# A change to a kernel

A Trainium2 kernel in raw Bass. Each change is traced through the code before it is run; then its result is given, and at the end why.

## The inputs

From the reference program:

~~~python
kernel_name = 'mk_audio_tower_d1_tok_audfeat768_r4_4eade9'
~~~

The reference program's inputs, by name, type and shape:

~~~text
x: float32 [128, 125, 192]
L0_tok_gamma: float32 [192]
L0_tok_beta: float32 [192]
L0_tok_w: float32 [192]
L0_tok_b: float32 [1]
L0_attn_w_qkv: float32 [192, 2304]
L0_attn_w_out: float32 [768, 192]
L0_attn_b_out: float32 [192]
L0_ffn_shared_gate: float32 [192, 384]
L0_ffn_shared_up: float32 [192, 384]
L0_ffn_shared_down: float32 [384, 192]
L0_ffn_routed_gate: float32 [3, 192, 384]
L0_ffn_routed_up: float32 [3, 192, 384]
L0_ffn_routed_down: float32 [3, 384, 192]
L0_ffn_router_w: float32 [192, 3]
L0_ffn_routing_bias: float32 [3]
~~~

## The kernel

This version passes the check below. Parts that the changes do not touch are left out, as marked.

~~~python
from contextlib import ExitStack
import concourse.bass as bass
from concourse import mybir
ALU = mybir.AluOpType
ACT = mybir.ActivationFunctionType
F32 = mybir.dt.float32
F32R = mybir.dt.float32r
F16 = mybir.dt.float16
I16 = mybir.dt.int16
U32 = mybir.dt.uint32
AX_X = mybir.AxisListType.X
LN_EPS = 1e-5
HEADS = 12
DH = 64
TOPK = 2
class Group:
    def __init__(self, reg, off=0):
        self.reg, self.off = reg, off
# ... lines 19 to 25 left out
def wait(eng, sem, g, per, k):
    v = g.count(per, k)
    if not isinstance(v, int) or v > 0:
        eng.wait_ge(sem, v)
def wait_apart(eng, sem, g, per, k, passed):
    wait(eng, sem, g, per, k)
    eng.sem_inc(passed, 1)
def audio_tower_kernel(nc, x, gamma, beta, tok_w, tok_b, w_qkv, w_out, b_out, sh_gate, sh_up, sh_down,
                       rt_gate, rt_up, rt_down, router_w, routing_bias, out):
    B, N, D = x.shape
    KEEP = int(N * 0.7)
    GB = 4
    NG = B // GB
    TOK = GB * KEEP
    NT = 3
    TT = TOK // NT
    D1 = 128
    D2 = D - D1
    INNER = HEADS * DH
    E = rt_gate.shape[0]
    NE = E + 1
    I = sh_gate.shape[1]
    IC = I // 128
# ... lines 49 to 59 stand in the diff
    PIECE = 768
    NPQ = 3 * INNER // PIECE
    NPW = WC // PIECE
    PIECES = [2, 0, 1] + list(range(NPQ, NPW))
    SCALE = DH ** -0.5
    assert TOK % NT == 0 and TOK <= 512 and NE * IC == UNITS and 2 * I == PIECE and E == 3 and TOPK == 2
    PAIRS = [(b, t) for b in range(GB) for t in range(NT)
             if b * KEEP < (t + 1) * TT and (b + 1) * KEEP > t * TT]
    NP = len(PAIRS)
    with ExitStack() as ctx:
        def sb(name, shape, dt=F32):
            return ctx.enter_context(nc.sbuf_tensor(name, shape, dt))
        def sem(name):
            return ctx.enter_context(nc.semaphore(name))
# ... lines 74 to 78 left out
        ident = sb("ident", [128, 128])
# ... lines 80 to 99 left out
        mask = sb("mask", [N, NP, TT], F16)
        h = sb("h", [TT, NT, D])
        hb = sb("hb", [TT, NT, D])
        h2 = sb("h2", [TT, NT, D])
        acc = sb("acc", [TT, NT, D])
        xn = sb("xn", [TT, NT, D])
        xs = sb("xs", [TT, NT, 3 * 128], F32R)
        lst = sb("lst", [TT, NT, 6])
        lmv = sb("lmv", [TT, NT, 2])
        lrs = sb("lrs", [TT, NT])
        xT = sb("xT", [128, 3, TOK], F32R)
# ... lines 111 to 127 stand in the diff
            "p (r a n) -> p r a n", r=2, a=2)
        spare = hT[:, :, :].rearrange("p c n -> p (c n)")[:, 4 * PIECE:4 * PIECE + 2 * D]
        wrow, brow = spare[:, 0:D], spare[:, D:2 * D]
        z = sb("z", [TT, NT, E])
        rjunk = sb("rjunk", [TT, E, D])
# ... lines 133 to 138 left out
        cw = sb("cw", [TT, NT, E])
        ps = ctx.enter_context(nc.psum_tensor("ps", [128, 8, 512], F32))
        GU0 = 4
# ... lines 142 to 152 stand in the diff
        S = {n: sem("s_" + n) for n in names}
        def bank(k, parts, cols):
# ... lines 155 to 160 stand in the diff
            wait(eng, S["prj_d"], g, len(DVE_OUT), d)
# ... lines 162 to 167 stand in the diff
            def bcast(dst, src, done):
                sp.dma_start(dst, src.partition_broadcast(128)).then_inc(S[done], 16)
            def load_x(g):
                v = g.index()
                src = x[v * GB:v * GB + GB] if isinstance(v, int) else x[bass.ds(v * GB, GB), :, :]
                sp.dma_start(xt[:, :, :], src.rearrange("b n d -> n b d")).then_inc(S["ld_x"], 16)
            def load_piece(k):
                if k >= 2:
                    if k - 2 < NPQ:
                        sp.wait_ge(S["w_los_d"], k - 1)
                    else:
                        sp.wait_ge(S["w_los_p"], k - 1 - NPQ)
                if k < NPQ:
                    c = PIECES[k]
                    parts = [(w_qkv[:, PIECE * c:PIECE * (c + 1)], 0, PIECE)]
                else:
                    e = k - NPQ
                    gt, up = (sh_gate, sh_up) if e == 0 else (rt_gate[e - 1], rt_up[e - 1])
                    parts = [(gt, 0, I), (up, I, 2 * I)]
                for w, a, b in parts:
                    sp.dma_start(stage[:, k % 2, 0, a:b], w[0:D1, :]).then_inc(S[f"ld_w{k % 2}"], 16)
                    sp.dma_start(stage[0:D2, k % 2, 1, a:b], w[D1:D, :]).then_inc(S[f"ld_w{k % 2}"], 16)
                    sp.dma_start(stage[D2:2 * D2, k % 2, 1, a:b], w[D1:D, :]).then_inc(S[f"ld_w{k % 2}"], 16)
            def store(g):
                wait_apart(sp, S["comb"], g, CS, CS, S["passed_s"])
                v = g.index()
                flat = out.rearrange("b k d -> (b k) d")
# ... lines 195 to 206 stand in the diff
            bcast(wrow, tok_w, "ld_const")
            bcast(brow, beta, "ld_const")
            sp.dma_start(score0[:, 1:2], tok_b.partition_broadcast(128)).then_inc(S["ld_const"], 16)
# ... lines 210 to 213 left out
            sp.dma_start(rjunk[:, :, :].rearrange("q e d -> q (e d)"),
                         router_w.rearrange("d e -> (d e)").partition_broadcast(TT)).then_inc(S["ld_bias"], 16)
            for k in range(2, NPQ):
                load_piece(k)
            sp.dma_start(w_o[:, :, :], w_out.rearrange("(c p) d -> p c d", p=128)).then_inc(S["ld_small"], 16)
            sp.dma_start(w_down[:, 0, :, :], sh_down.rearrange("(c p) d -> p c d", p=128)).then_inc(S["ld_small"], 16)
# ... lines 220 to 222 left out
            sp.wait_ge(S["f_dot"], GB)
# ... lines 224 to 228 left out
            def step(g, ffn, nxt, nxt2):
                if nxt2:
                    wait_apart(sp, S["f_dot"], g + 1, GB, GB, S["passed_s"])
# ... lines 232 to 234 left out
                if nxt:
# ... lines 236 to 238 left out
            with sp.Fori(2, NG - 2) as i:
# ... lines 240 to 243 left out
            sp.wait_ge(S["st_out"], 16 * NG)
        @block.tensor
        def _(pe):
# ... lines 247 to 253 stand in the diff
                last.then_inc(S["f_bc"], 1)
            def select(g):
                wait(pe, S["f_mask"], g, GB, GB)
                for t in range(NT):
                    mine = [n for n, (b, u) in enumerate(PAIRS) if u == t]
                    for n in mine:
                        last = mm(ps[0:TT, 3, 4 * t:4 * t + 1], mask[:, n, :], token[:, PAIRS[n][0]:PAIRS[n][0] + 1],
                                  start=(n == mine[0]), stop=(n == mine[-1]))
                last.then_inc(S["f_sel"], 1)
            def to_features(banks, done):
                for k in range(3):
                    for t in range(NT):
                        last = mm(ps[:, banks[k], t * TT:(t + 1) * TT], xs[:, t, 128 * k:128 * (k + 1)].bitcast(F32),
                                  ident[0:TT, 0:TT], start=True, stop=True, is_transpose=True)
                    last.then_inc(done, 1)
# ... lines 269 to 279 stand in the diff
                for n in range(NPR):
                    bk = GU0 + n % 4
                    if n < 4:
                        wait(pe, S["comb"], g + -2, CS, CS)
                    else:
                        m = n - 4
                        if m in DVE_OUT:
# ... lines 287 to 298 stand in the diff
                        dst = bank(bk, TT, VH)
                    for k, (hl, wc, xk) in enumerate(TERMS):
                        w = half[hl]
                        if n >= NV:
                            last = mm(dst, w[:, wc, 128 * c:128 * (c + 1)], xT[:, xk, :], start=(k == 0), stop=(k == 4))
                        else:
                            c0 = 2 * INNER + VH * f
                            last = mm(dst, xT[:, xk, TT * t:TT * (t + 1)], w[:, wc, c0:c0 + VH],
                                      start=(k == 0), stop=(k == 4))
                    last.then_inc(S["prj"], 1)
                    if n == 5 and rows is not None:
                        rank_rows(rows)
# ... lines 311 to 329 stand in the diff
                    last = mm(ps[0:KEEP, 2, k * KEEP:(k + 1) * KEEP], p[:, u % 2, k, :], ident[0:KEEP, 0:KEEP],
                              start=True, stop=True, is_transpose=True)
                last.then_inc(S["t_pe"], 1)
            def weigh_v(g, u, ranked=False):
                wait(pe, S["pte"], g, UNITS, u + 1)
                if u == 0:
# ... lines 336 to 345 stand in the diff
                if c == 0:
                    wait(pe, S["yev_a"], g, 2, 2)
                    wait(pe, S["yev_d"], g, 1, 1)
                    if g.reg is None and g.off == 0:
                        pe.wait_ge(S["w_his"], NPW)
                        pe.wait_ge(S["w_los_p"], NPW - NPQ)
                if c == 0 and projected:
                    copied(pe, g + 1, NPR - 1)
                if c == 0 and not projected:
                    wait(pe, S["comb"], g, CS, 0)
                if c >= 2:
                    wait(pe, S["hts"], g, HC, c - 1)
                e, ic = divmod(c, IC)
                for up in range(2):
                    dst = bank(GU0 + 2 * (c % 2) + up, 128, TOK)
                    c0 = 3 * INNER + e * 2 * I + up * I + 128 * ic
                    for k, (hl, wc, xk) in enumerate(TERMS):
# ... lines 363 to 373 stand in the diff
                    for c in range(IC):
                        ex = 2 * pair + e
# ... lines 376 to 400 stand in the diff
                        last.then_inc(S["wo_pe"], 1)
# ... lines 402 to 407 stand in the diff
                    if attn and s < UNITS:
                        scores(g, s)
                    if nxt and s == 0:
                        select(g + 1)
                    if ffn and s >= 1:
# ... lines 413 to 415 left out
                    if attn and s >= 2:
                        weigh_v(g, s - 2, nxt)
                if ffn:
                    down(g + -1, 0)
                if attn:
# ... lines 421 to 433 stand in the diff
                    project(g + 1, g + 2 if nxt2 else None, g)
                elif attn:
                    experts_to_features(g)
# ... lines 437 to 450 left out
        def _(act):
            af = nc.scalar.activation
            def split_weights(k):
# ... lines 454 to 456 left out
                af(w_hi[:, :, PIECE * c:PIECE * (c + 1)], stage[:, k % 2, :, :], ACT.Copy).then_inc(S["w_his"], 1)
            def high_part_tokens(g):
                wait(act, S["x_norm"], g, 1, 1)
                wait(act, S["yt_pe"], g + -1, 3, 0)
                af(xs[:, :, 0:D], xn[:, :, :], ACT.Copy).then_inc(S["x_hi"], 1)
            def high_part_experts(g, nxt):
                wait(act, S["y_norm"], g, 1, 1)
                if nxt:
                    wait(act, S["xt_pe"], g + 1, 3, 3)
                af(xs[:, :, 0:D], xn[:, :, :], ACT.Copy).then_inc(S["y_hi"], 1)
            def centre(g):
                wait(act, S["f_negmu"], g, 1, 1)
                wait(act, S["f_dot"], g, GB, 0)
                for b in range(GB):
                    af(xc[:, b, :], xt[:, b, :], ACT.Identity, bias=neg_mean[:, b:b + 1]).then_inc(S["f_xc"], 1)
            def features(dst, k, bk, src, g, done):
                wait(act, src, g, 3, k + 1)
                af(dst[:, k, :], bank(bk, 128, TOK), ACT.Copy).then_inc(done, 1)
# ... lines 475 to 489 stand in the diff
                    wait(act, S["pv_pe"], g, UNITS, u - 1)
                af(pT[:, u % 2, :, :], bank(2, KEEP, HU * KEEP).rearrange("q (a n) -> q a n", a=HU),
                   ACT.Copy).then_inc(S["pte"], 1)
            def tanh_gate(g, c):
                wait(act, S["gate_pe"], g, HC, c + 1)
                if c >= 2:
# ... lines 496 to 503 stand in the diff
            def step(g, ffn, nxt, nxt2, attn=True):
                for s in range(UNITS + 1):
                    if ffn and s >= 1:
                        tanh_gate(g + -1, s - 1)
                    if attn and s < UNITS:
# ... lines 509 to 526 stand in the diff
                    for n in ACT_OUT[0:5]:
                        projected(g + 1, n)
                if attn:
                    high_part_experts(g, nxt)
                if nxt:
                    for n in ACT_OUT[5:11]:
                        projected(g + 1, n)
                if attn:
                    features(yT, 0, 2, S["yt_pe"], g, S["yev_a"])
                    features(yT, 2, 1, S["yt_pe"], g, S["yev_a"])
                if nxt:
# ... lines 538 to 542 left out
            split_weights(0)
            centre(first)
            for k in range(1, NPQ):
# ... lines 546 to 553 stand in the diff
            step(first + 1, True, True, True)
            with act.Fori(2, NG - 2) as i:
                step(Group(i), True, True, True)
# ... lines 557 to 560 left out
        def _(dve):
            v = nc.vector
            def split_low(k):
                dve.wait_ge(S["w_his"], k + 1)
                c = PIECES[k]
                v.tensor_tensor(w_lo[:, :, PIECE * c:PIECE * (c + 1)], stage[:, k % 2, :, :],
                                w_hi[:, :, PIECE * c:PIECE * (c + 1)].bitcast(F32), ALU.subtract).then_inc(S["w_los_d"], 1)
# ... lines 568 to 588 left out
            def rank(g, b):
# ... lines 590 to 593 left out
                v.tensor_scalar(junk[:, 0, :], row, s, None, ALU.is_gt, ALU.add,
                                accum_out=rk[:, 0, b:b + 1]).then_inc(S["f_rank"], 1)
# ... lines 596 to 598 left out
            def masks(g):
# ... lines 600 to 607 left out
                for b in range(GB):
                    mine = [n for n, (c, t) in enumerate(PAIRS) if c == b]
# ... lines 610 to 612 left out
            def kept_numbers(g):
                wait(dve, S["f_sel"], g, 1, 1)
                wait(dve, S["f_row"], g, 1, 1)
                wait(dve, S["ld_h"], g, 16 * NT, 0)
                v.tensor_tensor(idx[:, :], ps[0:TT, 3, 0:4 * NT].rearrange("q (t c) -> q t c", c=4)[:, :, 0], row0[:, :],
                                ALU.add).then_inc(S["f_idx"], 1)
                wait(dve, S["f_idx"], g, 1, 1)
                v.tensor_scalar(row0[:, :], row0[:, :], float(GB * N), None, ALU.add).then_inc(S["f_row"], 1)
            def ln_stats(src, g, k):
                for t in range(NT):
                    v.bn_stats(lst[:, t, :], src[:, t, :]).then_inc(S[k + "_bn"], 1)
                wait_apart(dve, S[k + "_bn"], g, NT, NT, S["passed_d"])
                for t in range(NT):
                    v.bn_aggr(lmv[:, t, :], lst[:, t, :]).then_inc(S[k + "_aggr"], 1)
            def normalise(src, g, k, other, split):
                wait(dve, S[k + "_rstd"], g, 1, 1)
                wait(dve, S[other + "_hi"], split, 1, 1)
                wait(dve, S[other + "_lo"], split, 1, 1)
                for t in range(NT):
                    last = v.tensor_scalar(xn[:, t, :], src[:, t, :], lmv[:, t, 0:1], lrs[:, t:t + 1],
                                           ALU.subtract, ALU.mult)
                last.then_inc(S[k + "_norm"], 1)
            def features(dst, bk, src, g, done):
                wait(dve, src, g, 3, 2)
                v.tensor_copy(dst[:, 1, :], bank(bk, 128, TOK)).then_inc(done, 1)
# ... lines 638 to 672 stand in the diff
                v.scalar_tensor_tensor(out=t, in0=t, scalar=1.0, in1=bank(GU0 + 2 * (c % 2), 128, TOK), op0=ALU.add,
                                       op1=ALU.mult).then_inc(S["silus"], 1)
            def hidden(g, c):
                wait(dve, S["silus"], g, HC, c + 1)
                wait(dve, S["up_pe"], g, HC, c + 1)
                v.scalar_tensor_tensor(out=hT[:, c, :], in0=th[:, c % 2, :], scalar=0.5,
# ... lines 679 to 688 stand in the diff
                wait(dve, S["dn_pe"], g, 2 * NT, n + 1)
# ... lines 690 to 715 stand in the diff
                    wait(dve, S["y_norm"], g, 1, 1)
                for e in range(E):
                    n = t * E + e
                    wait(dve, S["rdot"], g, E * NT, n - E + 1)
                    v.tensor_tensor_reduce(out=rjunk[:, e, :], in0=xn[:, t, :], in1=w_router[0:TT, e, :], scale=1.0,
                                           scalar=0.0, op0=ALU.mult, op1=ALU.add,
                                           accum_out=z[:, t, e:e + 1]).then_inc(S["rdot"], 1)
            def router_logits(g):
                wait(dve, S["rdot"], g, E * NT, E * NT)
                v.tensor_tensor(z[:, :, :], z[:, :, :], bias_r[0:TT, :].unsqueeze(1).to_broadcast([TT, NT, E]),
                                ALU.add).then_inc(S["rz"], 1)
            def router_probs(g):
                wait(dve, S["rexp"], g, 1, 1)
                v.tensor_scalar(ez[:, :, :], ez[:, :, :], 1.0, None, ALU.add).then_inc(S["rone"], 1)
                wait(dve, S["rone"], g, 1, 1)
                v.reciprocal(pr[:, :, :], ez[:, :, :]).then_inc(S["rprob"], 1)
            def router_share(g):
                wait(dve, S["rkeep"], g, 4, 4)
                v.reciprocal(rden[:, :], den[:, :, 1]).then_inc(S["rden_s"], 1)
            def step(g, ffn, nxt, nxt2, attn=True):
                for s in range(UNITS + 1):
                    if attn and s == 1 and (g.reg is not None or g.off > 0):
                        router_probs(g + -1)
                    if attn and s == 4 and (g.reg is not None or g.off > 0):
                        router_share(g + -1)
# ... lines 741 to 800 stand in the diff
                if nxt:
                    projected(g + 1, 3)
                if attn:
                    normalise(h2, g, "y", "x", g + 1 if nxt else g)
                    router_dots(g, 0)
                    router_dots(g, 1)
                if nxt:
# ... lines 808 to 831 left out
            v.tensor_tensor(score0[:, 0:1], score0[:, 0:1], score0[:, 1:2], ALU.add).then_inc(S["c_s0"], 1)
# ... lines 833 to 841 left out
            split_low(0)
            score_dots(first)
            split_low(1)
            dve.wait_ge(S["c_mask"], 2 + NP + 1)
# ... lines 846 to 848 left out
            v.memset(row0[:, :], 0.0).then_inc(S["f_row"], 1)
            kept_numbers(first)
            for k in range(2, NPQ):
                split_low(k)
            dve.wait_ge(S["ld_h"], 16 * NT)
# ... lines 854 to 860 stand in the diff
                if n == 11:
                    for b in range(GB):
                        rank(first + 1, b)
# ... lines 864 to 872 left out
        def _(pool):
            q = nc.gpsimd
            q.memset(ident[:, :], 0.0).then_inc(S["c_ident"], 1)
# ... lines 876 to 890 left out
            def score_rstd(g):
                wait(pool, S["f_aggr"], g, GB, GB)
                wait(pool, S["f_scale"], g, 1, 0)
                q.tensor_tensor(rstd[:, :], mv[:, :, 1], eps[0:N, 0:GB], ALU.add).then_inc(S["f_eps"], 1)
                wait(pool, S["f_eps"], g, 1, 1)
                q.tensor_tensor(rstd[:, :], rstd[:, :], neg_half[0:N, 0:GB], ALU.pow).then_inc(S["f_rstd"], 1)
            def ln_rstd(g, k):
                wait(pool, S[k + "_aggr"], g, NT, NT)
                q.tensor_tensor(lrs[:, :], lmv[:, :, 1], eps[0:TT, 0:NT], ALU.add).then_inc(S[k + "_eps"], 1)
                wait(pool, S[k + "_eps"], g, 1, 1)
                q.tensor_tensor(lrs[:, :], lrs[:, :], neg_half[0:TT, 0:NT], ALU.pow).then_inc(S[k + "_rstd"], 1)
            def low_part(g, k):
                wait(pool, S[k + "_hi"], g, 1, 1)
                q.tensor_tensor(xs[:, :, D:D + D2], xn[:, :, D1:D], xs[:, :, D1:D].bitcast(F32), ALU.subtract)
                q.tensor_tensor(xs[:, :, 2 * 128:3 * 128], xn[:, :, 0:D1], xs[:, :, 0:D1].bitcast(F32),
                                ALU.subtract).then_inc(S[k + "_lo"], 1)
            def gather(g):
                wait(pool, S["f_idx"], g, 1, 1)
                wait(pool, S["hbs"], g, 1, 0)
                wait_apart(pool, S["x_norm"], g, 1, 0, S["passed_p"])
# ... lines 911 to 919 stand in the diff
                q.tensor_tensor(hb[:, :, :], h[:, :, :], bias_o[0:TT, :].unsqueeze(1).to_broadcast([TT, NT, D]),
                                ALU.add).then_inc(S["hbs"], 1)
            def router_pick(g):
                wait(pool, S["rprob"], g, 1, 1)
                wait(pool, S["comb"], g, CS, 0)
                p0, p1, p2 = (pr[:, :, e] for e in range(E))
                q.tensor_tensor(cmp[:, :, 0], p0, p1, ALU.subtract)
                q.tensor_tensor(cmp[:, :, 1], p0, p2, ALU.subtract)
                q.tensor_tensor(cmp[:, :, 2], p1, p2, ALU.subtract).then_inc(S["rcmp"], 1)
                wait_apart(pool, S["rcmp"], g, 4, 1, S["passed_p"])
                q.tensor_scalar(cmp[:, :, 0:3], cmp[:, :, 0:3], 0.0, None, ALU.is_ge).then_inc(S["rcmp"], 1)
                wait_apart(pool, S["rcmp"], g, 4, 2, S["passed_p"])
                q.tensor_scalar(cmp[:, :, 3:6], cmp[:, :, 0:3], -1.0, 1.0, ALU.mult, ALU.add).then_inc(S["rcmp"], 1)
# ... lines 933 to 935 left out
                q.tensor_tensor(keep[:, :, 2], cmp[:, :, 1], cmp[:, :, 2], ALU.mult).then_inc(S["rcmp"], 1)
                wait_apart(pool, S["rcmp"], g, 4, 4, S["passed_p"])
                q.tensor_scalar(keep[:, :, :], keep[:, :, :], -1.0, 1.0, ALU.mult, ALU.add).then_inc(S["rkeep"], 1)
                wait(pool, S["rkeep"], g, 4, 1)
                q.tensor_tensor(keep[:, :, :], keep[:, :, :], pr[:, :, :], ALU.mult).then_inc(S["rkeep"], 1)
                wait(pool, S["rkeep"], g, 4, 2)
                q.tensor_tensor(den[:, :, 0], keep[:, :, 0], keep[:, :, 1], ALU.add).then_inc(S["rkeep"], 1)
                wait(pool, S["rkeep"], g, 4, 3)
                q.tensor_tensor(den[:, :, 1], den[:, :, 0], keep[:, :, 2], ALU.add).then_inc(S["rkeep"], 1)
                wait(pool, S["rden_s"], g, 1, 1)
                q.tensor_tensor(cw[:, :, :], keep[:, :, :], rden[:, :].unsqueeze(2).to_broadcast([TT, NT, E]),
                                ALU.mult).then_inc(S["cws"], 1)
            def split_low(k):
                pool.wait_ge(S["w_his"], k + 1)
                c = PIECES[k]
                q.tensor_tensor(w_lo[:, :, PIECE * c:PIECE * (c + 1)], stage[:, k % 2, :, :],
                                w_hi[:, :, PIECE * c:PIECE * (c + 1)].bitcast(F32), ALU.subtract).then_inc(S["w_los_p"], 1)
            def step(g, ffn, nxt, nxt2, attn=True):
                if nxt:
                    gather(g + 1)
# ... lines 956 to 967 stand in the diff
                    ln_rstd(g, "y")
                if nxt:
                    residual_bias(g + 1)
                if attn:
                    low_part(g, "y")
            first = Group(None)
# ... lines 974 to 980 stand in the diff
            residual_bias(first)
            step(first, False, True, True)
# ... lines 983 to 1009 left out
~~~

## The check

Each version is built for the chip and then run in the instruction-level simulator with its race detector on. The run must end, and the outputs must be finite and agree with the reference within bounds. A version can fail by a data race, a semaphore race, a deadlock, NaN or inf, wrong values, a read of memory that it has not written, or a refusal by the build. The simulator fills memory that was never written with NaN and refuses most reads of bytes that still belong to an earlier tile. The race detector takes semaphore waits and drains, with what follows from them, as order. Queue order serves between TensorE's matmuls and transposes, except in the row-tile case below; on another engine it does not order a compute instruction's write after an earlier compute instruction's read, whatever the distance. It also counts as data races, when nothing orders them, two engines on one PSUM bank and 32-partition quadrant, reads included; two matmuls from different row tiles of one tiling mode into one bank and quadrant; and two Pool instructions in which different Q7 cores both read or both write the same 16 partitions, the cores being counted from each operand's start partition. A wait on an engine's compute instruction covers its earlier compute instructions. Most reads of SBUF or PSUM bytes last written under another tensor's name are refused, padding included.

## Change 1, to the kernel above

~~~diff
--- before.py
+++ after.py
@@ -49,11 +49,9 @@
     HC = NE * IC
     QK = 2 * INNER // 128
     OC = INNER // 128
-    HU = 4
-    UNITS = GB * HEADS // HU
-    PH = HEADS // 2
+    HU = GB
+    UNITS = HEADS
     VH = INNER // 2
-    VW = DH + 1
     NV = 2 * NT
     NPR = NV + QK
     WC = 3 * INNER + NE * 2 * I
@@ -111,17 +109,14 @@
         yT = sb("yT", [128, 3, TOK], F32R)
         qk = sb("qk", [128, QK, TOK])
         oT = qk[:, 0:OC, :]
-        v1 = sb("v1", [KEEP, GB, HEADS, VW])
-        def pairs_of(u):
-            return [divmod(HU * (u // 2) + i, PH) for i in range(HU)]
+        v1 = sb("v1", [KEEP, GB, INNER])
+        vt = sb("vt", [TT, NT, INNER])
         p = sb("p", [KEEP, 2, HU, KEEP])
         pT = sb("pT", [KEEP, 2, HU, KEEP])
         mx = sb("mx", [KEEP, 2, HU])
+        nmx = sb("nmx", [KEEP, 2, HU])
+        psum = sb("psum", [KEEP, 2, HU])
         rsum = sb("rsum", [KEEP, 2, HU])
-        o_v = sb("o_v", [128, GB * PH * 2 * DH])
-        o = o_v[0:KEEP, :].rearrange("q (n d) -> q n d", d=2 * DH)
-        vt = o_v[0:TT, 0:NT * HEADS * VW].rearrange("q (t n) -> q t n", t=NT)
-        vth = o_v[0:TT, 0:NT * HEADS * VW].rearrange("q (t a d) -> q t a d", t=NT, a=HEADS)
         hT = sb("hT", [128, HC, TOK])
         th = sb("th", [128, 2, TOK])
         stage = hT[:, :, :].rearrange("p c n -> p (c n)")[:, 0:4 * PIECE].rearrange(
@@ -142,11 +137,11 @@
         names = """ld_const ld_bias ld_w0 ld_w1 ld_x st_out ld_small
             c_ident c_mask c_ones c_neg c_gw c_bw c_s0 c_rw w_his w_los_d w_los_p
             f_bn f_aggr f_negmu f_eps f_rstd f_xc f_dot f_scale f_score f_bc f_rank f_rk f_mask
-            f_sel f_row f_idx ld_h ld_v v_ones hbs
+            f_sel f_row f_idx ld_h ld_v hbs
             x_bn x_aggr x_eps x_rstd x_norm x_hi x_lo
             y_bn y_aggr y_eps y_rstd y_norm y_hi y_lo
             xt_pe xev_a xev_d prj prj_a prj_d
-            s_pe smax ssub sexp t_pe pte pv_pe orec onm ot_pe oev_a oev_d wo_pe h2s
+            s_pe smax snmx sexp srec pnm t_pe pte pv_pe oev_a oev_d wo_pe h2s
             yt_pe yev_a yev_d gate_pe up_pe tanhs silus hts dn_pe comb
             passed_d passed_p passed_s
             rdot rz rexp rone rprob rcmp rkeep rden_s cws""".split()
@@ -155,6 +150,9 @@
             return ps[0:parts, k, 0:cols]
         DVE_OUT = [n for n in range(NPR) if n % 4 == 3]
         ACT_OUT = [n for n in range(NPR) if n % 4 != 3]
+        def qk_chunk(n):
+            c, k = divmod(n - NV, 2)
+            return OC * k + c
         def copied(eng, g, n):
             d, a = sum(m <= n for m in DVE_OUT), sum(m <= n for m in ACT_OUT)
             wait(eng, S["prj_a"], g, len(ACT_OUT), a)
@@ -162,6 +160,8 @@
         TERMS = [("lo", 0, 0), ("hi", 0, 2), ("lo", 1, 1), ("hi", 1, 1), ("hi", 0, 0)]
         half = {"hi": w_hi, "lo": w_lo}
         CS = 4 * NT
+        def tile_and_pair(n):
+            return [(0, 0), (1, 0), (0, 1), (1, 1), (2, 0), (2, 1)][n]
         block = ctx.enter_context(nc.Block())
         @block.sync
         def _(sp):
@@ -195,12 +195,11 @@
                 dst = flat[v * TOK:(v + 1) * TOK] if isinstance(v, int) else flat[bass.ds(v * TOK, TOK), :]
                 sp.dma_start(dst.rearrange("(t q) d -> q t d", t=NT), acc[:, :, :]).then_inc(S["st_out"], 16)
             def align_v(g):
-                wait_apart(sp, S["v_ones"], g, 1, 1, S["passed_s"])
                 wait_apart(sp, S["prj_a"], g, len(ACT_OUT), sum(n < NV for n in ACT_OUT), S["passed_s"])
                 wait_apart(sp, S["prj_d"], g, len(DVE_OUT), sum(n < NV for n in DVE_OUT), S["passed_s"])
                 for b, t in PAIRS:
                     lo, hi = max(b * KEEP, t * TT), min((b + 1) * KEEP, (t + 1) * TT)
-                    sp.dma_start(v1[lo - b * KEEP:hi - b * KEEP, b, :, :].rearrange("q a d -> q (a d)"),
+                    sp.dma_start(v1[lo - b * KEEP:hi - b * KEEP, b, :],
                                  vt[lo - t * TT:hi - t * TT, t, :]).then_inc(S["ld_v"], 16)
             load_x(Group(None))
             bcast(gw[:, :], gamma, "ld_const")
@@ -247,7 +246,7 @@
             mm = nc.tensor.matmul
             def rank_rows(g):
                 wait(pe, S["f_score"], g, 1, 1)
-                wait(pe, S["xev_d"], g + -1, 1, 1)
+                wait(pe, S["h2s"], g + -2, 2, 2)
                 for b in range(GB):
                     last = mm(ps[0:N, 3, b * N:(b + 1) * N], score[:, 2, b:b + 1].to_broadcast([N, N]),
                               ident[0:N, 0:N], start=True, stop=True, is_transpose=True)
@@ -269,11 +268,9 @@
             def tokens_to_features(g):
                 wait(pe, S["x_hi"], g, 1, 1)
                 wait(pe, S["x_lo"], g, 1, 1)
+                wait(pe, S["sexp"], g, HU * UNITS, 0)
                 wait(pe, S["pte"], g, UNITS, 0)
-                wait(pe, S["onm"], g, UNITS, 0)
-                wait(pe, S["oev_a"], g, OC // 2, 0)
-                wait(pe, S["f_idx"], g, 1, 1)
-                to_features((2, 3, 0), S["xt_pe"])
+                to_features((0, 1, 2), S["xt_pe"])
             def project(g, rows, experts):
                 wait(pe, S["xev_a"], g, 2, 2)
                 wait(pe, S["xev_d"], g, 1, 1)
@@ -287,12 +284,12 @@
                             wait(pe, S["prj_d"], g, len(DVE_OUT), DVE_OUT.index(m) + 1)
                         else:
                             wait(pe, S["prj_a"], g, len(ACT_OUT), ACT_OUT.index(m) + 1)
-                    if g.reg is None and g.off == 0 and (n == 0 or n >= NV and (n - NV) % (PIECE // 128) == 0):
-                        k = 1 if n == 0 else 2 + (n - NV) // (PIECE // 128)
+                    if g.reg is None and g.off == 0 and n in (0, NV, NV + 1):
+                        k = 1 if n == 0 else 2 + n - NV
                         pe.wait_ge(S["w_his"], k)
                         pe.wait_ge(S["w_los_d"], k)
                     if n >= NV:
-                        c = n - NV
+                        c = qk_chunk(n)
                         dst = bank(bk, 128, TOK)
                     else:
                         t, f = divmod(n, 2)
@@ -311,19 +308,20 @@
                     if n == 13 and experts is not None:
                         experts_to_features(experts)
             def scores(g, u):
+                c, r = u // 2, DH * (u % 2)
+                if u % 2 == 0:
+                    copied(pe, g, NV + 2 * c + 1)
                 if u == 0:
-                    copied(pe, g, NPR - 1)
                     wait(pe, S["yev_d"], g + -1, 1, 1)
                     wait(pe, S["yev_a"], g + -1, 2, 2)
                 if u >= 2:
-                    wait(pe, S["ssub"], g, UNITS, u - 1)
-                r = DH * (u % 2)
-                for i, (b, c) in enumerate(pairs_of(u)):
-                    last = mm(ps[0:KEEP, u % 2, i * KEEP:(i + 1) * KEEP], qk[r:r + DH, c, KEEP * b:KEEP * (b + 1)],
-                              qk[r:r + DH, QK // 2 + c, KEEP * b:KEEP * (b + 1)], start=True, stop=True)
+                    wait(pe, S["sexp"], g, HU * UNITS, HU * (u - 1))
+                for b in range(GB):
+                    last = mm(ps[0:KEEP, u % 2, b * KEEP:(b + 1) * KEEP], qk[r:r + DH, c, KEEP * b:KEEP * (b + 1)],
+                              qk[r:r + DH, OC + c, KEEP * b:KEEP * (b + 1)], start=True, stop=True)
                 last.then_inc(S["s_pe"], 1)
             def transpose_p(g, u):
-                wait(pe, S["sexp"], g, UNITS, u + 1)
+                wait(pe, S["pnm"], g, UNITS, u + 1)
                 if u > 0:
                     wait(pe, S["pte"], g, UNITS, u)
                 for k in range(HU):
@@ -336,10 +334,11 @@
                     wait(pe, S["ld_v"], g, 16 * NP, 16 * NP)
                 if u == 0 and ranked:
                     wait(pe, S["f_idx"], g + 1, 1, 1)
-                if u > 0:
-                    wait(pe, S["onm"], g, UNITS, u)
-                for i, (b, c) in enumerate(pairs_of(u)):
-                    last = mm(ps[0:KEEP, 3, i * VW:(i + 1) * VW], pT[:, u % 2, i, :], v1[:, b, 2 * c + u % 2, :],
+                c, r = u // 2, DH * (u % 2)
+                if u % 2 == 0 and c > 0:
+                    wait(pe, S["oev_d" if c % 2 else "oev_a"], g, OC // 2, (c + 1) // 2)
+                for b in range(GB):
+                    last = mm(ps[r:r + DH, 3, b * KEEP:(b + 1) * KEEP], v1[:, b, DH * u:DH * (u + 1)], pT[:, u % 2, b, :],
                               start=True, stop=True)
                 last.then_inc(S["pv_pe"], 1)
             def gate_up(g, c, projected):
@@ -363,11 +362,13 @@
                         last = mm(dst, half[hl][:, wc, c0:c0 + 128], yT[:, xk, :], start=(k == 0), stop=(k == 4))
                     last.then_inc(S["up_pe" if up else "gate_pe"], 1)
             def down(g, n):
-                t, pair = divmod(n, 2)
+                t, pair = tile_and_pair(n)
                 if n == 0:
-                    wait(pe, S["hts"], g, HC, HC)
+                    wait(pe, S["hts"], g, HC, HC - 1)
                     if g.reg is None and g.off == 0:
                         pe.wait_ge(S["ld_small"], 16 * (1 + NE))
+                if n == 2:
+                    wait(pe, S["hts"], g, HC, HC)
                 if n >= 4:
                     wait(pe, S["comb"], g, CS, 2 * (n - 3))
                 for e in range(2):
@@ -376,25 +377,17 @@
                         last = mm(ps[0:TT, GU0 + n % 4, D * e:D * (e + 1)], hT[:, ex * IC + c, TT * t:TT * (t + 1)],
                                   w_down[:, ex, c, :], start=(c == 0), stop=(c == IC - 1))
                 last.then_inc(S["dn_pe"], 1)
-            def out_to_features(g, c):
-                if c == 0:
-                    wait(pe, S["onm"], g, UNITS, UNITS)
-                    wait(pe, S["ssub"], g, UNITS, UNITS)
-                if c >= 2:
-                    wait(pe, S["oev_a" if c % 2 == 0 else "oev_d"], g, OC // 2, c // 2)
-                for b in range(GB):
-                    last = mm(ps[:, c % 2, KEEP * b:KEEP * (b + 1)], o[:, b * PH + c, :],
-                              ident[0:KEEP, 0:KEEP], start=True, stop=True, is_transpose=True)
-                last.then_inc(S["ot_pe"], 1)
             def project_out(g, nxt):
                 wait(pe, S["oev_a"], g, OC // 2, OC // 2)
                 wait(pe, S["oev_d"], g, OC // 2, OC // 2)
                 if nxt:
                     wait(pe, S["xev_a"], g + 1, 2, 1)
+                else:
+                    wait(pe, S["sexp"], g, HU * UNITS, HU * UNITS)
                 if g.reg is None and g.off == 0:
                     pe.wait_ge(S["ld_small"], 16 * (1 + NE))
                 for t in range(NT):
-                    dst = ps[0:TT, 1, t * D:(t + 1) * D] if t < NT - 1 else ps[0:TT, 2, 0:D]
+                    dst = ps[0:TT, 3, t * D:(t + 1) * D] if t < NT - 1 else ps[0:TT, 0, 0:D]
                     for c in range(OC):
                         last = mm(dst, oT[:, c, TT * t:TT * (t + 1)], w_o[:, c, :], start=(c == 0), stop=(c == OC - 1))
                     if t >= NT - 2:
@@ -402,6 +395,7 @@
             def experts_to_features(g):
                 wait(pe, S["y_hi"], g, 1, 1)
                 wait(pe, S["y_lo"], g, 1, 1)
+                wait(pe, S["h2s"], g, 2, 2)
                 to_features((2, 0, 1), S["yt_pe"])
             def step(g, ffn, nxt, nxt2, attn=True):
                 for s in range(UNITS + 1):
@@ -421,13 +415,11 @@
                     weigh_v(g, UNITS - 1)
                 if ffn:
                     down(g + -1, 1)
-                for c in range(OC):
-                    if attn:
-                        out_to_features(g, c)
-                    if ffn and c + 2 < 2 * NT:
-                        down(g + -1, c + 2)
                 if nxt:
                     tokens_to_features(g + 1)
+                if ffn:
+                    for n in range(2, 2 * NT):
+                        down(g + -1, n)
                 if attn:
                     project_out(g, nxt)
                 if nxt:
@@ -475,15 +467,17 @@
             def projected(g, n):
                 wait(act, S["prj"], g, NPR, n + 1)
                 if n >= NV:
-                    af(qk[:, n - NV, :], bank(GU0 + n % 4, 128, TOK), ACT.Copy).then_inc(S["prj_a"], 1)
+                    af(qk[:, qk_chunk(n), :], bank(GU0 + n % 4, 128, TOK), ACT.Copy).then_inc(S["prj_a"], 1)
                 else:
                     t, f = divmod(n, 2)
-                    af(vth[:, t, f * 6:f * 6 + 6, 0:DH],
-                       bank(GU0 + n % 4, TT, VH).rearrange("q (a d) -> q a d", d=DH), ACT.Copy).then_inc(S["prj_a"], 1)
+                    af(vt[:, t, VH * f:VH * (f + 1)], bank(GU0 + n % 4, TT, VH), ACT.Copy).then_inc(S["prj_a"], 1)
             def exponentials(g, u):
-                wait(act, S["ssub"], g, UNITS, u + 1)
-                v = p[:, u % 2, :, :]
-                af(v, v, ACT.Exp, scale=SCALE).then_inc(S["sexp"], 1)
+                wait(act, S["snmx"], g, UNITS, u + 1)
+                if u >= 2:
+                    wait(act, S["t_pe"], g, UNITS, u - 1)
+                for b in range(GB):
+                    af(p[:, u % 2, b, :], ps[0:KEEP, u % 2, b * KEEP:(b + 1) * KEEP], ACT.Exp, scale=SCALE,
+                       bias=nmx[:, u % 2, b:b + 1], accum_out=psum[:, u % 2, b:b + 1]).then_inc(S["sexp"], 1)
             def copy_pT(g, u):
                 wait(act, S["t_pe"], g, UNITS, u + 1)
                 if u >= 2:
@@ -496,8 +490,8 @@
                     wait(act, S["hts"], g, HC, c - 1)
                 af(th[:, c % 2, :], bank(GU0 + 2 * (c % 2), 128, TOK), ACT.Tanh, scale=0.5).then_inc(S["tanhs"], 1)
             def out_features(g, c):
-                wait(act, S["ot_pe"], g, OC, c + 1)
-                af(oT[:, c, :], bank(c % 2, 128, TOK), ACT.Copy).then_inc(S["oev_a"], 1)
+                wait(act, S["pv_pe"], g, UNITS, 2 * c + 2)
+                af(oT[:, c, :], bank(3, 128, TOK), ACT.Copy).then_inc(S["oev_a"], 1)
             def router_exp(g):
                 wait(act, S["rz"], g, 1, 1)
                 af(ez[:, :, :], z[:, :, :], ACT.Exp, scale=-1.0).then_inc(S["rexp"], 1)
@@ -509,18 +503,15 @@
                         exponentials(g, s)
                     if attn and s >= 1:
                         copy_pT(g, s - 1)
+                    if nxt and s == 8:
+                        high_part_tokens(g + 1)
+                    if attn and s in (3, 7, 11):
+                        out_features(g, s // 2 - 1)
                     if not ffn and s % 3 == 1 and s < UNITS:
                         split_weights(NPQ + s // 3)
-                if attn:
-                    out_features(g, 0)
-                    out_features(g, 2)
-                if nxt:
-                    high_part_tokens(g + 1)
-                if attn:
-                    out_features(g, 4)
-                if nxt:
-                    features(xT, 0, 2, S["xt_pe"], g + 1, S["xev_a"])
-                    features(xT, 2, 0, S["xt_pe"], g + 1, S["xev_a"])
+                if nxt:
+                    features(xT, 0, 0, S["xt_pe"], g + 1, S["xev_a"])
+                    features(xT, 2, 2, S["xt_pe"], g + 1, S["xev_a"])
                 if nxt2:
                     centre(g + 2)
                 if nxt:
@@ -546,8 +537,8 @@
                 split_weights(k)
             high_part_tokens(first)
             centre(first + 1)
-            features(xT, 0, 2, S["xt_pe"], first, S["xev_a"])
-            features(xT, 2, 0, S["xt_pe"], first, S["xev_a"])
+            features(xT, 0, 0, S["xt_pe"], first, S["xev_a"])
+            features(xT, 2, 2, S["xt_pe"], first, S["xev_a"])
             for n in ACT_OUT:
                 projected(first, n)
             step(first, False, True, True)
@@ -638,35 +629,25 @@
             def projected(g, n):
                 wait(dve, S["prj"], g, NPR, n + 1)
                 if n >= NV:
-                    v.tensor_copy(qk[:, n - NV, :], bank(GU0 + n % 4, 128, TOK)).then_inc(S["prj_d"], 1)
+                    v.tensor_copy(qk[:, qk_chunk(n), :], bank(GU0 + n % 4, 128, TOK)).then_inc(S["prj_d"], 1)
                 else:
                     t, f = divmod(n, 2)
-                    v.tensor_copy(vth[:, t, f * 6:f * 6 + 6, 0:DH],
-                                  bank(GU0 + n % 4, TT, VH).rearrange("q (a d) -> q a d", d=DH)).then_inc(S["prj_d"], 1)
+                    v.tensor_copy(vt[:, t, VH * f:VH * (f + 1)], bank(GU0 + n % 4, TT, VH)).then_inc(S["prj_d"], 1)
             def row_max(g, u):
                 wait(dve, S["s_pe"], g, UNITS, u + 1)
                 v.tensor_reduce(mx[:, u % 2, :], bank(u % 2, KEEP, HU * KEEP).rearrange("q (a m) -> q a m", a=HU),
                                 AX_X, ALU.max).then_inc(S["smax"], 1)
-            def shift_scores(g, u):
                 wait(dve, S["smax"], g, UNITS, u + 1)
                 if u >= 2:
-                    wait(dve, S["t_pe"], g, UNITS, u - 1)
-                v.tensor_tensor(p[:, u % 2, :, :], bank(u % 2, KEEP, HU * KEEP).rearrange("q (a m) -> q a m", a=HU),
-                                mx[:, u % 2, :].unsqueeze(2).to_broadcast([KEEP, HU, KEEP]),
-                                ALU.subtract).then_inc(S["ssub"], 1)
-            def row_sums(g, u):
-                wait(dve, S["pv_pe"], g, UNITS, u + 1)
-                s = bank(3, KEEP, HU * VW).rearrange("q (a d) -> q a d", a=HU)
-                v.reciprocal(rsum[:, u % 2, :], s[:, :, DH]).then_inc(S["orec"], 1)
-            def normalise_out(g, u):
-                s = bank(3, KEEP, HU * VW).rearrange("q (a d) -> q a d", a=HU)
-                wait(dve, S["orec"], g, UNITS, u + 1)
-                if u == 0:
-                    wait(dve, S["ld_v"], g, 16 * NP, 16 * NP)
-                k = HU * (u // 2)
-                v.tensor_tensor(o[:, k:k + HU, DH * (u % 2):DH * (u % 2 + 1)], s[:, :, 0:DH],
-                                rsum[:, u % 2, :].unsqueeze(2).to_broadcast([KEEP, HU, DH]),
-                                ALU.mult).then_inc(S["onm"], 1)
+                    wait(dve, S["sexp"], g, HU * UNITS, HU * (u - 1))
+                v.tensor_scalar(nmx[:, u % 2, :], mx[:, u % 2, :], -SCALE, None, ALU.mult).then_inc(S["snmx"], 1)
+            def normalise_weights(g, u):
+                wait(dve, S["sexp"], g, HU * UNITS, HU * (u + 1))
+                v.reciprocal(rsum[:, u % 2, :], psum[:, u % 2, :]).then_inc(S["srec"], 1)
+                wait(dve, S["srec"], g, UNITS, u + 1)
+                v.tensor_tensor(p[:, u % 2, :, :], p[:, u % 2, :, :],
+                                rsum[:, u % 2, :].unsqueeze(2).to_broadcast([KEEP, HU, KEEP]),
+                                ALU.mult).then_inc(S["pnm"], 1)
             def gated(g, c):
                 wait(dve, S["tanhs"], g, HC, c + 1)
                 t = th[:, c % 2, :]
@@ -679,10 +660,10 @@
                                        in1=bank(GU0 + 2 * (c % 2) + 1, 128, TOK),
                                        op0=ALU.mult, op1=ALU.mult).then_inc(S["hts"], 1)
             def out_features(g, c):
-                wait(dve, S["ot_pe"], g, OC, c + 1)
-                v.tensor_copy(oT[:, c, :], bank(c % 2, 128, TOK)).then_inc(S["oev_d"], 1)
+                wait(dve, S["pv_pe"], g, UNITS, 2 * c + 2)
+                v.tensor_copy(oT[:, c, :], bank(3, 128, TOK)).then_inc(S["oev_d"], 1)
             def combine(g, n):
-                t, pair = divmod(n, 2)
+                t, pair = tile_and_pair(n)
                 if n == 0:
                     wait(dve, S["cws"], g, 1, 1)
                     wait(dve, S["st_out"], g, 16, 0)
@@ -690,26 +671,27 @@
                 bk = ps[0:TT, GU0 + n % 4, :]
                 a = acc[:, t, :]
                 def mine(k):
-                    wait(dve, S["comb"], g, CS, 4 * t + k)
+                    wait(dve, S["comb"], g, CS, k)
+                before = [i for i in range(n) if tile_and_pair(i)[0] == t]
                 if pair == 0:
                     v.tensor_tensor(a, bk[:, 0:D], h2[:, t, :], ALU.add).then_inc(S["comb"], 1)
-                    mine(1)
+                    mine(2 * n + 1)
                     v.scalar_tensor_tensor(out=a, in0=bk[:, D:2 * D], scalar=cw[:, t, 0:1], in1=a, op0=ALU.mult,
                                            op1=ALU.add).then_inc(S["comb"], 1)
                 else:
-                    mine(2)
+                    mine(2 * before[0] + 2)
                     v.scalar_tensor_tensor(out=a, in0=bk[:, 0:D], scalar=cw[:, t, 1:2], in1=a, op0=ALU.mult,
                                            op1=ALU.add).then_inc(S["comb"], 1)
-                    mine(3)
+                    mine(2 * n + 1)
                     v.scalar_tensor_tensor(out=a, in0=bk[:, D:2 * D], scalar=cw[:, t, 2:3], in1=a, op0=ALU.mult,
                                            op1=ALU.add).then_inc(S["comb"], 1)
             def residual(g):
                 wait(dve, S["hbs"], g, 1, 1)
                 wait(dve, S["wo_pe"], g, 2, 1)
-                v.tensor_tensor(h2[:, 0:2, :], ps[0:TT, 1, 0:2 * D].rearrange("q (t d) -> q t d", t=2), hb[:, 0:2, :],
+                v.tensor_tensor(h2[:, 0:2, :], ps[0:TT, 3, 0:2 * D].rearrange("q (t d) -> q t d", t=2), hb[:, 0:2, :],
                                 ALU.add).then_inc(S["h2s"], 1)
                 wait(dve, S["wo_pe"], g, 2, 2)
-                v.tensor_tensor(h2[:, 2, :], ps[0:TT, 2, 0:D], hb[:, 2, :], ALU.add).then_inc(S["h2s"], 1)
+                v.tensor_tensor(h2[:, 2, :], ps[0:TT, 0, 0:D], hb[:, 2, :], ALU.add).then_inc(S["h2s"], 1)
                 wait(dve, S["h2s"], g, 2, 2)
             def router_dots(g, t):
                 if t == 0:
@@ -741,60 +723,43 @@
                     if not attn and s == 0:
                         router_probs(g + -1)
                         router_share(g + -1)
-                    if attn and s >= 3:
-                        row_sums(g, s - 3)
+                    if attn and s >= 1:
+                        normalise_weights(g, s - 1)
                     if ffn and s >= 2:
                         gated(g + -1, s - 2)
-                    if attn and s >= 3:
-                        normalise_out(g, s - 3)
                     if attn and s < UNITS:
                         row_max(g, s)
                     if ffn and s >= 2:
                         hidden(g + -1, s - 2)
-                    if attn and s < UNITS:
-                        shift_scores(g, s)
+                    if attn and s in (5, 9):
+                        out_features(g, s // 2 - 1)
                     if nxt and s == 0:
                         kept_numbers(g + 1)
-                if attn:
-                    row_sums(g, UNITS - 2)
+                    if nxt and s == 5:
+                        wait(dve, S["ld_h"], g + 1, 16 * NT, 16 * NT)
+                        ln_stats(h, g + 1, "x")
+                    if nxt and s == 7:
+                        normalise(h, g + 1, "x", "y", g + -1)
                 if ffn:
                     gated(g + -1, HC - 1)
-                if attn:
-                    normalise_out(g, UNITS - 2)
-                if ffn:
                     hidden(g + -1, HC - 1)
-                if attn:
-                    row_sums(g, UNITS - 1)
-                    normalise_out(g, UNITS - 1)
-                if ffn:
                     combine(g + -1, 0)
-                if nxt:
-                    wait(dve, S["ld_h"], g + 1, 16 * NT, 16 * NT)
-                    ln_stats(h, g + 1, "x")
-                if attn:
-                    out_features(g, 1)
+                if attn:
+                    out_features(g, OC - 1)
                 if ffn:
                     combine(g + -1, 1)
                 if nxt:
-                    normalise(h, g + 1, "x", "y", g + -1)
-                if ffn:
-                    combine(g + -1, 2)
-                if attn:
-                    out_features(g, 3)
-                if ffn:
-                    combine(g + -1, 3)
+                    features(xT, 1, S["xt_pe"], g + 1, S["xev_d"])
                 if nxt2:
                     score_stats(g + 2)
                 if ffn:
-                    combine(g + -1, 4)
-                if attn:
-                    out_features(g, 5)
-                if nxt:
-                    features(xT, 3, S["xt_pe"], g + 1, S["xev_d"])
-                if ffn:
-                    combine(g + -1, 5)
+                    combine(g + -1, 2)
+                    combine(g + -1, 3)
                 if nxt2:
                     score_dots(g + 2)
+                if ffn:
+                    combine(g + -1, 4)
+                    combine(g + -1, 5)
                 if attn:
                     residual(g)
                     ln_stats(h2, g, "y")
@@ -854,7 +819,7 @@
             ln_stats(h, first, "x")
             normalise(h, first, "x", "y", first + -1)
             score_stats(first + 1)
-            features(xT, 3, S["xt_pe"], first, S["xev_d"])
+            features(xT, 1, S["xt_pe"], first, S["xev_d"])
             score_dots(first + 1)
             for n in DVE_OUT:
                 projected(first, n)
@@ -911,9 +876,6 @@
                 for t in range(NT):
                     pool.indirect_dma_start(h[:, t, :], None, x.rearrange("b n d -> (b n) d"),
                                             bass.IndirectOffsetOnAxis(ap=idx[:, t:t + 1], axis=0)).then_inc(S["ld_h"], 16)
-            def ones_of_v(g):
-                wait_apart(pool, S["ot_pe"], g, OC, 0, S["passed_p"])
-                q.memset(vth[:, :, :, DH], 1.0).then_inc(S["v_ones"], 1)
             def residual_bias(g):
                 wait(pool, S["ld_h"], g, 16 * NT, 16 * NT)
                 wait(pool, S["h2s"], g, 2, 0)
@@ -956,12 +918,16 @@
                 if ffn:
                     router_pick(g + -1)
                 else:
-                    for k in range(NPQ, NPW):
-                        split_low(k)
+                    split_low(NPQ)
+                    split_low(NPQ + 1)
                 if nxt:
                     ln_rstd(g + 1, "x")
+                if not ffn:
+                    split_low(NPQ + 2)
+                if nxt:
                     low_part(g + 1, "x")
-                    ones_of_v(g + 1)
+                if not ffn:
+                    split_low(NPQ + 3)
                 if nxt2:
                     score_rstd(g + 2)
                 if attn:
@@ -974,7 +940,6 @@
             score_rstd(first)
             pool.wait_ge(S["ld_bias"], 48)
             gather(first)
-            ones_of_v(first)
             ln_rstd(first, "x")
             low_part(first, "x")
             score_rstd(first + 1)
~~~

### Trace

1. The diff in order.
   - Constants: `HU = GB` gives 4 and `UNITS = HEADS` gives 12; `PH`, `VW` go.
   - SBUF: `v1` becomes [KEEP, 4, 768], `vt` gets its own tensor, `nmx` and `psum` are new, `o_v` goes.
   - Semaphores: `v_ones`, `ssub`, `orec`, `onm`, `ot_pe` go; `snmx`, `srec`, `pnm` come.
   - `qk_chunk` and `tile_and_pair` set new orders; `align_v` loses the ones wait and copies whole rows.
   - PE: `rank_rows` waits on `h2s`; token transposes use banks 0, 1, 2; the first projection's weight waits change.
   - PE: `scores` handles one head for four batches; `weigh_v` writes transposed output into bank 3; `down` is reordered; `project_out` uses banks 3 and 0; `out_to_features` is gone.
   - ACT: exponentials read PSUM with bias and accumulator; `out_features` reads bank 3 at s = 3, 7, 11.
   - DVE: `normalise_weights` replaces the output normalisation; `out_features` runs at s = 5, 9 and after the loop; `combine` counts change.
   - Pool: no ones; weight splits are spread out.

2. Sizes. `INNER` is 768, E is 3, NE is 4, and `NE * IC == UNITS` with `2 * I == PIECE` gives IC = 3, HC = 12. Bytes per partition: `v1` falls from 12480 to 12288, `o_v` frees 12288, `vt` takes 9216, and `nmx` with `psum` take 64. SBUF use shrinks, so space is no concern.

3. First projection: are the weights present? `PIECES = [2, 0, 1]`, so k=1 covers v, k=2 covers q, k=3 covers the key columns. `qk_chunk(6)` is 0 and `qk_chunk(7)` is 6, the first q and the first k chunk. The waits at n = 0, 6, 7 are 1, 2, 3, each on `w_his` and `w_los_d`. n=17 gives c=5, k=1, chunk 11. All 12 chunks are covered and closed by those waits.

4. Scores and exponentials. Unit u is head u, with c = u // 2 and rows at 0 or 64; `copied(pe, g, NV + 2 * c + 1)` covers both chunks. Even heads always use bank 0 with row tile 0, odd heads bank 1 with row tile 64, so the row tiles of this mode do not share a score bank. Is a bank rewritten under a reader? Scores u=2 waits for `sexp` ≥ 4, which is all four exponentials of u=0, and these wait for `snmx`, which follows that unit's `smax`. That orders both readers.

5. Buffers `p`, `psum`, `nmx`, `rsum`. ACT at u=2 waits for `t_pe` ≥ 1, which follows `pnm` ≥ 1, which follows the reciprocal's read of `psum`. `nmx` at u=2 waits for `sexp` ≥ 4. `rsum` is rewritten after `sexp` ≥ 12 for u=2, which implies `t_pe` ≥ 1 and so `pnm` ≥ 1. The softmax buffers are ordered. `nmx`, `psum` and `rsum` are all written before their first reads, and the [P, 1] bias and accumulator operands are legal forms for an ACTIVATE.

6. Bank 3 handover in `weigh_v`. Unit u writes `ps[r:r + DH, 3, ...]`; a pair 2c, 2c+1 fills all 128 partitions, and one `out_features(g, c)` reads them. The next pair may start only when pair c-1 has been read. Who reads which pair? ACT runs `out_features(g, s // 2 - 1)` at s = 3, 7, 11: pairs 0, 2, 4, on `oev_a`. DVE at s = 5, 9 takes pairs 1, 3, and `out_features(g, OC - 1)` takes 5, on `oev_d`.

7. The wait there is `wait(pe, S["oev_d" if c % 2 else "oev_a"], g, OC // 2, (c + 1) // 2)`. By hand:
   - u=2, c=1: `oev_d` ≥ 1 in the first group. The pair to protect is 0, read by ACT and counted on `oev_a`. The first `oev_d` increment belongs to pair 1.
   - u=4, c=2: `oev_a` ≥ 1, which is pair 0, while pair 1 is the one to protect.
   - u=10, c=5: `oev_d` ≥ 3, which is pair 5 itself.
   For odd c the wait names the evacuation of the very pair about to be written.

8. Can anything else raise `oev_d` to 1 in the first group? The only increment printed is in DVE `out_features`, which first does `wait(dve, S["pv_pe"], g, UNITS, 2 * c + 2)`. With c=1 that is `pv_pe` ≥ 4, reached only after `weigh_v` of u=2 and u=3. u=2 is the instruction waiting. The circle is closed: PE waits for `oev_d` 1, DVE for `pv_pe` 4. `Group.count` is left out, but its use elsewhere, `wait(eng, S["comb"], g, CS, CS)` as all of a group, fixes its meaning; `Group(None)` with off 0 gives plain k.

9. The state when it stops. In the first `step`, PE passes s=3 (`weigh_v` 1, giving `pv_pe` 2), so ACT can evacuate pair 0. At s=4 PE issues scores 4 and stalls in `weigh_v(g, 2)`. DVE at s=5 then stalls in `row_max(g, 5)` for `s_pe` ≥ 6, before it even reaches its `out_features`. ACT and the rest follow.

10. Does a fault come earlier? Before that point bank 3 holds rank rows and the selection; `weigh_v` u=0 waits for `f_idx` of g + 1, which follows `kept_numbers`' read. Token transposes in banks 0, 1, 2 precede scores of the same group through `xev` waits in `project`. `rank_rows(first + 1)` waits on `h2s` of a negative group, hence on nothing, and no `project_out` has run yet. `align_v` waits for all v copies before its DMAs, and `weigh_v` u=0 waits on `ld_v`. No earlier race appears.

11. Later places: `combine` counts 2n+1 and `2 * before[0] + 2` match `tile_and_pair`; `residual` reads banks 3 and 0 as written. They are never reached in trouble.

12. Forecast: the wait at u=2 in the first group can never be met, on any schedule, so the run stalls there; no wrong number or race is expected first.

Verdict before the run: it deadlocks (chance of passing: 2 in 100).

### Result

The version deadlocked.

~~~text
DeadlockException: Deadlock detected!
simulate(): machine quiescent with 44 timeline(s) still parked — deadlock:
  core 0 I-119: parked on SemWait { wait: SyncWait { sync_type: semaphore, id: 155, ant_name: Some("s_prj_a"), wait_mode: sem_ge_imm, wait_value: Some(19), wait_reg: None }, receive_overhead_ns: 0 }
  core 0 I-3232: parked on SemWait { wait: SyncWait { sync_type: semaphore, id: 159, ant_name: Some("s_snmx"), wait_mode: sem_ge_imm, wait_value: Some(6), wait_reg: None }, receive_overhead_ns: 4 }
  core 0 I-431: parked on SemWait { wait: SyncWait { sync_type: semaphore, id: 167, ant_name: Some("s_oev_d"), wait_mode: sem_ge_imm, wait_value: Some(1), wait_reg: None }, receive_overhead_ns: 29 }
  core 0 I-4436: parked on SemWait { wait: SyncWait { sync_type: semaphore, id: 157, ant_name: Some("s_s_pe"), wait_mode: sem_ge_imm, wait_value: Some(6), wait_reg: None }, receive_overhead_ns: 7 }
[cut]
~~~

## Trying a fix

Steps 6 to 8 found it. Instruction I-431, waiting for `s_oev_d` at 1, matches `weigh_v` at u = 2; I-4436, waiting for `s_s_pe` at 6, matches `row_max(g, 5)`. The counts `(c + 1) // 2` fit pair c - 1 once the two names change places.

~~~diff
--- before.py
+++ after.py
@@ -337,5 +337,5 @@
                 c, r = u // 2, DH * (u % 2)
                 if u % 2 == 0 and c > 0:
-                    wait(pe, S["oev_d" if c % 2 else "oev_a"], g, OC // 2, (c + 1) // 2)
+                    wait(pe, S["oev_a" if c % 2 else "oev_d"], g, OC // 2, (c + 1) // 2)
                 for b in range(GB):
                     last = mm(ps[r:r + DH, 3, b * KEEP:(b + 1) * KEEP], v1[:, b, DH * u:DH * (u + 1)], pT[:, u % 2, b, :],
~~~

For c = 1 to 5 the waits become `oev_a` 1, `oev_d` 1, `oev_a` 2, `oev_d` 2, `oev_a` 3, exactly the evacuations of pairs 0 to 4. Each needs only earlier `pv_pe` counts, so the circle opens, and bank 3 is not rewritten under its reader. No count or space total changes. The main risk is a second fault in the reordered later code, which the stall hid; the printed orders and counts there appear consistent. Chance of passing: 84 in 100.

The patched version passed the check.

The run confirms that the deadlock is gone and that no later fault was hidden behind it in the simulator; the patched version was not run on a chip. The patch cures the fault: each wait now names the read of the previous pair. It adds no wait and gives up nothing of the change. The one edited line serves every pair after the first, odd and even, and the printed code shows no other place to mend.

## Why change 1 failed

The rule: a producer's next write over the same contents of a PSUM bank must be ordered after the read of the previous contents, by a wait on that read or on something that follows it. It must never wait on a read of what it has yet to write. Before the change one engine, DVE, read every unit's output from bank 3, and `wait(pe, S["onm"], g, UNITS, u)` covered it. The change split the reads between ACT and DVE by parity, so the name in this wait, which for odd c alone orders the next pair's writes, should follow pair c - 1.

The Trainium skill's page "Debugging Trainium Hangs" lists unsatisfiable semaphore waits as a cause of hangs, so a chip would hang too (not run).

The trace in hindsight. The forecast was right. Steps 7 and 8 decided it, and they hold; step 9's stall in `row_max(g, 5)` is borne out by the message. Step 8 rested on the left-out `Group.count`; the printed wait values 1 and 19 agree with its reading. Step 7 also noted that even c names a pair too early ("pair 1 is the one to protect" at u = 4). That wait was never reached in a run of this version, and in the patched version `oev_d` ≥ 1 is asked there.

To carry over. Where a change splits the evacuation of one PSUM bank between engines, list for each producer trip which engine's semaphore counts the previous trip's read. Check that the trip's waits cover that read, directly or through something that follows it, and that none of them needs the trip's own read.
